# A change to a kernel

A Trainium2 kernel in raw Bass. Each change is traced through the code before it is run; then its result is given, and at the end why.

## The inputs

The reference program's inputs, by name, type and shape:

~~~text
L0_attn_x: float32 [2, 2048, 256]
L0_attn_ln1_w: float32 [256]
L0_attn_ln1_b: float32 [256]
L0_attn_ln2_w: float32 [256]
L0_attn_ln2_b: float32 [256]
L0_attn_in_proj_w: float32 [1024, 256]
L0_attn_conv_w: float32 [512, 1, 4]
L0_attn_conv_b: float32 [512]
L0_attn_x_proj_w: float32 [160, 512]
L0_attn_dt_proj_w: float32 [512, 128]
L0_attn_dt_proj_b: float32 [512]
L0_attn_A_log: float32 [512, 16]
L0_attn_D_skip: float32 [512]
L0_attn_out_proj_w: float32 [256, 512]
L0_attn_ff_proj_w: float32 [1024, 256]
L0_attn_ff_out_w: float32 [256, 512]
L0_ffn_router_w: float32 [256, 8]
L0_ffn_Wa: float32 [8, 256, 128]
L0_ffn_Wb: float32 [8, 128, 256]
~~~

## The kernel

This version passes the check below. Parts that the changes do not touch are left out, as marked.

~~~python
import math
from contextlib import ExitStack
import concourse.bass as bass
from concourse import mybir
B, L, DM, DI, S, TAPS, DTR, HID = 2, 2048, 256, 512, 16, 4, 128, 1024
NE, RANK = 8, 128
P = 128
T = 256
SUB = T // P
KM = DM // P
NJ = DI // P
NC = L // T
G = 4
NG = S // G
RINGG = 2
RA = 4
RC = 4
RX = 2
HALVES = 2
PAIR = NJ // HALVES
FILLS = S * HALVES
BANKS_BX = 3
F1 = HID // 2 // P
EPS = 1e-5
NORM_FLOOR = 1e-12
LIFT = 20
ONE_PASS_SUM = True
C_CONVW, C_CONVB, C_DTB, C_DSKIP, C_ALOG = 0, NJ * TAPS, NJ * TAPS + NJ, NJ * TAPS + 2 * NJ, NJ * TAPS + 3 * NJ
C_LN1W = C_ALOG + NJ * S
C_LN1B, C_LN2W, C_LN2B = C_LN1W + KM, C_LN1W + 2 * KM, C_LN1W + 3 * KM
NPAR = C_LN1W + 4 * KM
IN_UNITS = ["uT", "x0", "x1"]
DT_UNITS = ["low", "dt0", "dt1", "BT", "z0", "z1", "UT0", "UT1"]
BACK_UNITS = ["YG0", "YG1", "op", "vT", "G0", "G1", "A0", "A1", "fo", "xeT"]
TAIL_UNITS = ["rt", "cT", "wa0", "wa1", "wa2", "wa3", "wb"]
LINKS_IN = 1
LINKS_BACK = 2
LINKS_TAIL = 10
def count(per_step, step, k):
    c, b = step
    value = c * (2 * per_step) + (per_step * b + k)
    return max(value, 0) if isinstance(value, int) else value
def is_first(step):
    return isinstance(step[0], int) and step == (0, 0)
def is_last(step):
    return isinstance(step[0], int) and step == (NC - 1, B - 1)
def prev(step):
    c, b = step
    return (c, 0) if b else (c - 1, 1)
def bx_bank(fill):
    return fill % BANKS_BX
def bx_before(fill):
    return fill - BANKS_BX if fill >= BANKS_BX else (30, 31, 29)[fill] - FILLS
def h_slot(s):
    return s % 3 if s < S - 1 else 1
def h_before(s):
    if s == S - 1:
        return S - 3
    return s - 3 if s >= 3 else (12, 15, 14)[s] - S
def drive(eng, enter, ready, main, back, tail):
    def iteration(t, k, n, r, e):
        for s in range(S):
            if n:
                main(s, n, 0)
            if t:
                tail(s, t)
            if k:
                back(s, k)
            if r:
                ready(s, r)
            if e:
                enter(s, e)
            if n:
                main(s, n, 1)
    iteration(None, None, None, None, (0, 0))
    iteration(None, None, None, (0, 0), (0, 1))
    iteration(None, None, (0, 0), (0, 1), (1, 0))
    iteration(None, (0, 0), (0, 1), (1, 0), (1, 1))
    iteration((0, 0), (0, 1), (1, 0), (1, 1), (2, 0))
    iteration((0, 1), (1, 0), (1, 1), (2, 0), (2, 1))
    with eng.Fori(2, NC - 1) as c:
        iteration((c - 1, 0), (c - 1, 1), (c, 0), (c, 1), (c + 1, 0))
        iteration((c - 1, 1), (c, 0), (c, 1), (c + 1, 0), (c + 1, 1))
    iteration((NC - 2, 0), (NC - 2, 1), (NC - 1, 0), (NC - 1, 1), None)
    iteration((NC - 2, 1), (NC - 1, 0), (NC - 1, 1), None, None)
    iteration((NC - 1, 0), (NC - 1, 1), None, None, None)
    iteration((NC - 1, 1), None, None, None, None)
def mamba_moe(nc, x, params, w_in, w_x, w_dt, w_out, w_ff, w_fo, w_a, w_b, w_r, bc_scratch, cw_scratch, out):
    f32 = mybir.dt.float32
    ALU = mybir.AluOpType
    ACT = mybir.ActivationFunctionType
    X = mybir.AxisListType.X
# ... lines 93 to 95 left out
    with ctx:
        def sb(name, shape):
            return ctx.enter_context(nc.sbuf_tensor(name, shape, f32))
        def sem(name):
            return ctx.enter_context(nc.semaphore(name))
# ... lines 101 to 139 left out
        BT = sb("BT", [P, B, SUB, S])
        uTs = sb("uTs", [P, B, SUB, DI])
        sz = sb("sz", [P, B, SUB, DI])
        bxT = sb("bxT", [P, RX, SUB, DI])
        bC = sb("bC", [P, RINGG, G, T])
        dA = sb("dA", [P, RA, NJ, T])
        h = sb("h", [P, 3, NJ, T])
        hC = sb("hC", [P, RC, NJ, T])
        state = sb("state", [P, B, NJ, S])
        xb = sb("xb", [P, SUB, DM])
# ... lines 150 to 166 left out
        rden = sb("rden", [P, SUB])
        cw = sb("cw", [P, SUB, NE])
        cT = sb("cT", [NE, T])
        cbc = sb("cbc", [P, NE, T])
        u = sp_l
        hg = yg
        def pairs(half):
            return nx[:, half, 0:SUB * NE * NE].rearrange("p (j e f) -> p j e f", j=SUB, e=NE)
        gt, eq = pairs(0), pairs(1)
        psx = [ctx.enter_context(nc.psum_tensor(f"psx{i}", [P, PAIR, T], f32)) for i in range(BANKS_BX)]
        psy = [ctx.enter_context(nc.psum_tensor(f"psy{i}", [P, DI], f32)) for i in range(SUB)]
        psf = ctx.enter_context(nc.psum_tensor("psf", [P, 2, T], f32))
        psb = ctx.enter_context(nc.psum_tensor("psb", [P, 2, T], f32))
        pst = ctx.enter_context(nc.psum_tensor("pst", [P, 2, T], f32))
        loaded = {k: sem(f"loaded_{k}") for k in ("par", "in", "x", "dt", "out", "ff", "fo", "a", "b", "r")}
        ident_zero, ident_ready, skip_ready = sem("ident_zero"), sem("ident_ready"), sem("skip_ready")
        earlier_one, earlier_ready = sem("earlier_one"), sem("earlier_ready")
        consts_ready, state_zero, halo_zero = sem("consts_ready"), sem("state_zero"), sem("halo_zero")
        a_exp, a_ready, ln_one_ready = sem("a_exp"), sem("a_ready"), sem("ln_one_ready")
        filled_in, filled_dt, filled_back, filled_tail = (sem("filled_in"), sem("filled_dt"), sem("filled_back"),
                                                          sem("filled_tail"))
        xf_loaded, xb_loaded, xk_copied = sem("xf_loaded"), sem("xb_loaded"), sem("xk_copied")
        stats = [sem(f"stats{k}") for k in range(3)]
        lnv_done = [sem(f"lnv_done{k}") for k in range(4)]
        rstd_done = [sem(f"rstd_done{k}") for k in range(4)]
        var2_done = sem("var2_done")
        xn_done, un_done, uT_done = sem("xn_done"), sem("un_done"), sem("uT_done")
        halo_set, halo_kept, xm_done = sem("halo_set"), sem("halo_kept"), sem("xm_done")
        tap0_done, conv_tap, xc_done = sem("tap0_done"), sem("conv_tap"), sem("xc_done")
        low_done, bc_done, bc_stored = sem("low_done"), sem("bc_done"), sem("bc_stored")
        c_loaded = [sem(f"c_loaded{i}") for i in range(RINGG)]
        relu_done, sp_exp, sp_ln = sem("relu_done"), sem("sp_exp"), sem("sp_ln")
        sp_fix, sp_rest, dt_done, u_done = sem("sp_fix"), sem("sp_rest"), sem("dt_done"), sem("u_done")
        BT_done, uTs_done, z_copied, sz_done = sem("BT_done"), sem("uTs_done"), sem("z_copied"), sem("sz_done")
        bxT_done, bx_filled = sem("bxT_done"), sem("bx_filled")
        exp_done, scan_done, state_saved = sem("exp_done"), sem("scan_done"), sem("state_saved")
        hc_done, skip_added, y_summed = sem("hc_done"), sem("skip_added"), sem("y_summed")
        yg_done, yg_moved = sem("yg_done"), sem("yg_moved")
        x1_done, x1x_done, vn_done, vT_done = sem("x1_done"), sem("x1x_done"), sem("vn_done"), sem("vT_done")
        gate_done, hg_done = sem("gate_done"), sem("hg_done")
        x2_done, xe_done, eT_done = sem("x2_done"), sem("xe_done"), sem("eT_done")
        nrm_done, lnn_done, rn_done = sem("nrm_done"), sem("lnn_done"), sem("rn_done")
        lg_done, lgm_done, pr_done = sem("lg_done"), sem("lgm_done"), sem("pr_done")
        cw_done, cT_done, cw_stored, cbc_loaded = sem("cw_done"), sem("cT_done"), sem("cw_stored"), sem("cbc_loaded")
        hE_done, fin_done, out_stored = sem("hE_done"), sem("fin_done"), sem("out_stored")
        in_chain, back_chain, tail_chain = sem("in_chain"), sem("back_chain"), sem("tail_chain")
        def pcol(col):
            return par[:, col:col + 1]
        def in_fill(name, m):
            return count(len(IN_UNITS), m, IN_UNITS.index(name) + 1)
        def dt_fill(name, m):
            return count(len(DT_UNITS), m, DT_UNITS.index(name) + 1)
        def back_fill(name, m):
            return count(len(BACK_UNITS), m, BACK_UNITS.index(name) + 1)
        def tail_fill(name, m):
            return count(len(TAIL_UNITS), m, TAIL_UNITS.index(name) + 1)
        block = ctx.enter_context(nc.Block())
        @block.sync
        def _(sp):
            def flat(w):
                return w[:, :, :].rearrange("p k m -> p (k m)") if len(w.shape) == 3 else w[:, :]
            def value(v):
                if not isinstance(v, int):
                    sp.compute_val(v)
                return v
            def load_x(m):
                copied = value(count(1, m, 0))
                sp.wait_ge(xn_done, copied)
                sp.dma_start(xf[:, :, :], x_v[m[0], m[1]]).then_inc(xf_loaded, 16)
            sp.dma_start(par[:, :], params).then_inc(loaded["par"], 16)
            load_x((0, 0))
            for key, dst, src in (("in", w_in_sb, w_in), ("x", w_x_sb, w_x), ("dt", w_dt_sb, w_dt)):
                sp.dma_start(flat(dst), src).then_inc(loaded[key], 16)
            late = [("out", w_out_sb, w_out), ("ff", w_ff_sb, w_ff), ("fo", w_fo_sb, w_fo), ("r", w_r_sb, w_r),
                    ("a", w_a_sb, w_a), ("b", w_b_sb, w_b)]
            def load_c(m, g, multiplied):
                sp.wait_ge(hc_done, multiplied)
                sp.dma_start(bC[:, g % RINGG], bc_scratch[m[1]][g * G:(g + 1) * G, :].partition_broadcast(P)
                             ).then_inc(c_loaded[g % RINGG], 16)
            def enter(s, m):
                if s == 0 and not is_first(m):
                    load_x(m)
                if s == 15 and is_first(m):
                    for key, dst, src in late:
                        sp.dma_start(flat(dst), src).then_inc(loaded[key], 16)
            def ready(s, m):
                if s == 2:
                    spread, made = value(count(16 * NG // RINGG, m, -16 * NG // RINGG)), value(count(1, m, 1))
                    for i in range(RINGG):
                        sp.wait_ge(c_loaded[i], spread)
                    sp.wait_ge(bc_done, made)
                    sp.dma_start(bc_scratch[m[1]], bc[S:2 * S, :]).then_inc(bc_stored, 16)
                if s == 8:
                    gone, made = value(count(1, m, -1)), value(count(1, m, 1))
                    sp.wait_ge(x1_done, gone)
                    sp.wait_ge(xn_done, made)
                    sp.dma_start(xk[:, m[1]], xn[:, m[1]]).then_inc(xk_copied, 16)
                if s == 13:
                    stored = value(count(16, m, 16))
                    multiplied = value(count(S, m, G * (1 - RINGG)))
                    sp.wait_ge(bc_stored, stored)
                    load_c(m, 0, multiplied)
            def main(s, n, part):
                if part == 0 and s in (0, 4, 8):
                    load_c(n, 1 + s // 4, value(count(S, n, G * (2 + s // 4 - RINGG))))
            def back(s, m):
                if s == 1:
                    added = value(count(1, m, 0))
                    sp.wait_ge(x2_done, added)
                    sp.dma_start(xb[:, :, :], x_v[m[0], m[1]]).then_inc(xb_loaded, 16)
            def tail(s, m):
                if s == 6:
                    spread, made = value(count(16, m, 0)), value(count(1, m, 1))
                    stored, weighed = value(count(16, m, 16)), value(count(len(TAIL_UNITS), m, 0))
                    sp.wait_ge(cbc_loaded, spread)
                    sp.wait_ge(cT_done, made)
                    sp.dma_start(cw_scratch, cT[:, :]).then_inc(cw_stored, 16)
                    sp.wait_ge(cw_stored, stored)
                    sp.wait_ge(filled_tail, weighed)
                    sp.dma_start(cbc[:, :, :], cw_scratch.partition_broadcast(P)).then_inc(cbc_loaded, 16)
                if s == 14:
                    sp.wait_ge(loaded["par"], 16)
                    done = value(count(1, m, 1))
                    sp.wait_ge(fin_done, done)
                    sp.dma_start(out_v[m[0], m[1]], x2[:, m[1]]).then_inc(out_stored, 16)
            drive(sp, enter, ready, main, back, tail)
            sp.wait_ge(out_stored, 16 * B * NC)
        @block.gpsimd
        def _(pool):
            nc.gpsimd.memset(ident[:, :], 0.0).then_inc(ident_zero, 1)
            pool.wait_ge(ident_zero, 1)
            nc.gpsimd.affine_select(out=ident[:, :], in_=ident[:, :], compare_op=ALU.not_equal, fill=1.0,
                                    base=0, pattern=[[-1, P]], channel_multiplier=1).then_inc(ident_ready, 1)
            nc.gpsimd.memset(earlier[:, :, :], 1.0).then_inc(earlier_one, 1)
            pool.wait_ge(earlier_one, 1)
            nc.gpsimd.affine_select(out=earlier[:, :, :], in_=earlier[:, :, :], compare_op=ALU.is_gt, fill=0.0,
                                    base=0, pattern=[[1, NE], [-1, NE]], channel_multiplier=0
                                    ).then_inc(earlier_ready, 1)
            nc.gpsimd.memset(state[:, :, :, :], 0.0).then_inc(state_zero, 1)
            nc.gpsimd.memset(halo[:, :, :, :], 0.0).then_inc(halo_zero, 1)
            pool.wait_ge(ident_ready, 1)
            pool.wait_ge(loaded["par"], 16)
            for j in range(NJ):
                last = nc.gpsimd.tensor_scalar(skip[:, j, :], ident[:, :], pcol(C_DSKIP + j), None, ALU.mult)
            last.then_inc(skip_ready, 1)
            def value(v):
                if not isinstance(v, int):
                    pool.compute_val(v)
                return v
            def normalise(k, dst, src, done):
                for j in range(SUB):
                    last = nc.gpsimd.tensor_scalar(dst[:, j, :], src[:, j, :], mv[k][:, j, 0:1],
                                                   rstd[k + 1][:, j:j + 1], ALU.subtract, ALU.mult)
                last.then_inc(done, 1)
            def enter(s, m):
                b = m[1]
                if s == 2:
                    copied, scaled = value(count(16, m, -16)), value(count(1, m, 1))
                    pool.wait_ge(ident_ready, 1)
                    pool.wait_ge(xk_copied, copied)
                    pool.wait_ge(rstd_done[0], scaled)
                    for j in range(SUB):
                        last = nc.gpsimd.tensor_scalar(xn[:, b, j, :], xf[:, j, :], mv[0][:, j, 0:1],
                                                       rstd[0][:, j:j + 1], ALU.subtract, ALU.mult)
                    last.then_inc(xn_done, 1)
                    turned = value(count(len(IN_UNITS), m, 1 - len(IN_UNITS)))
                    pool.wait_ge(ident_ready, 1)
                    pool.wait_ge(filled_in, turned)
                    pool.wait_ge(rstd_done[1], scaled)
                    pool.wait_ge(xn_done, scaled)
                    for j in range(SUB):
                        last = nc.gpsimd.tensor_scalar(un[:, j, :], xn[:, b, j, :], rstd[1][:, j:j + 1], None, ALU.mult)
                    last.then_inc(un_done, 1)
            def ready(s, m):
                b = m[1]
                if s == 5:
                    pool.wait_ge(sp_fix, count(1, m, 1))
                    nc.gpsimd.tensor_tensor(sp_l[:, :, :], sp_l[:, :, :], sp_e[:, :, :], ALU.subtract
                                            ).then_inc(sp_rest, 1)
                    pool.wait_ge(relu_done, count(2, m, 2))
                    pool.wait_ge(sp_rest, count(1, m, 1))
                    nc.gpsimd.tensor_tensor(dt[:, b], dt[:, b], sp_l[:, :, :], ALU.add).then_inc(dt_done, 1)
                if s == 6:
                    pool.wait_ge(dt_done, count(1, m, 1))
                    pool.wait_ge(xc_done, count(1, m, 1))
                    nc.gpsimd.tensor_tensor(u[:, :, :], dt[:, b], xc[:, b], ALU.mult).then_inc(u_done, 1)
                if s in (14, 15):
                    weigh_u(s - 14, m)
            def weigh_u(s, n):
                turned = value(count(FILLS, n, HALVES * (s - RX + 1)))
                if s == 0:
                    tokens, inputs = value(count(1, n, 1)), value(count(2, n, 2))
                pool.wait_ge(ident_ready, 1)
                if s == 0:
                    pool.wait_ge(BT_done, tokens)
                    pool.wait_ge(uTs_done, inputs)
                pool.wait_ge(bx_filled, turned)
                for j in range(SUB):
                    last = nc.gpsimd.tensor_scalar(bxT[:, s % RX, j, :], uTs[:, n[1], j, :], BT[:, n[1], j, s:s + 1],
                                                   None, ALU.mult)
                last.then_inc(bxT_done, 1)
            def main(s, n, part):
                if part == 0 and s + 2 < S:
                    weigh_u(s + 2, n)
                if part == 1:
                    g = s // G
                    pool.wait_ge(scan_done, count(FILLS, n, HALVES * (s + 1)))
                    if s % G == 0:
                        pool.wait_ge(c_loaded[g % RINGG], count(16 * NG // RINGG, n, 16 * (g // RINGG + 1)))
                    pool.wait_ge(y_summed, count(S, n, s + 1 - RC))
                    nc.gpsimd.tensor_tensor(hC[:, s % RC], h[:, h_slot(s)],
                                            bC[:, g % RINGG, s % G:s % G + 1, :].to_broadcast([P, NJ, T]),
                                            ALU.mult).then_inc(hc_done, 1)
            def back(s, m):
                if s == 6:
                    pool.wait_ge(xb_loaded, count(16, m, 16))
                    pool.wait_ge(x1_done, count(1, m, 1))
                    nc.gpsimd.tensor_tensor(xb[:, :, :], x1[:, :, :], xb[:, :, :], ALU.add).then_inc(x1x_done, 1)
                    weighed, scaled = value(count(1, m, 0)), value(count(1, m, 1))
                    pool.wait_ge(ident_ready, 1)
                    pool.wait_ge(cw_done, weighed)
                    pool.wait_ge(rstd_done[2], scaled)
                    normalise(1, nx, x1, vn_done)
                if s == 14:
                    turned, scaled = value(back_fill("vT", m)), value(count(1, m, 1))
                    pool.wait_ge(ident_ready, 1)
                    pool.wait_ge(filled_back, turned)
                    pool.wait_ge(rstd_done[3], scaled)
                    normalise(2, nx, x2[:, m[1]], xe_done)
            drive(pool, enter, ready, main, back, lambda s, m: None)
        @block.scalar
        def _(act):
            def use_log_exp():
                nc.scalar.preload_act_table_set("natural_log_exp_and_others")
            act.wait_ge(loaded["par"], 16)
            act.wait_ge(consts_ready, 3)
            nc.scalar.preload_act_table_set("natural_log")
            nc.scalar.activation(ln_one[:, :], one_c[:, :], ACT.Ln).then_inc(ln_one_ready, 1)
            use_log_exp()
            nc.scalar.activation(neg_a[:, :, :], par[:, C_ALOG:C_ALOG + NJ * S].rearrange("p (j s) -> p j s", s=S),
                                 ACT.Exp).then_inc(a_exp, 1)
            def inv_std(k, var, m):
                nc.scalar.activation(lnv[k][:, :], var, ACT.Ln, bias=eps_c[:, :]).then_inc(lnv_done[k], 1)
                act.wait_ge(lnv_done[k], count(1, m, 1))
                return nc.scalar.activation(rstd[k][:, :], lnv[k][:, :], ACT.Exp, scale=-0.5)
            def enter(s, m):
                b = m[1]
                if s == 1:
                    act.wait_ge(stats[0], count(1, m, 1))
                    inv_std(0, mv[0][:, :, 1], m)
                    nc.scalar.activation(ivar[:, :], lnv[0][:, :], ACT.Exp, scale=-1.0).then_inc(rstd_done[0], 1)
                    act.wait_ge(rstd_done[0], count(1, m, 1))
                    for j in range(SUB):
                        last = nc.scalar.activation(var2[:, j:j + 1], mv[0][:, j, 1:2], ACT.Identity,
                                                    scale=ivar[:, j:j + 1])
                    last.then_inc(var2_done, 1)
                    act.wait_ge(var2_done, count(1, m, 1))
                    inv_std(1, var2[:, :], m).then_inc(rstd_done[1], 1)
                if s == 3:
                    act.wait_ge(filled_in, in_fill("uT", m))
                    for k in range(KM):
                        last = nc.scalar.activation(uT[:, b, k, :], psf[:, k, :], ACT.Identity, scale=pcol(C_LN1W + k),
                                                    bias=pcol(C_LN1B + k))
                    last.then_inc(uT_done, 1)
                if s == 4:
                    if is_first(m):
                        act.wait_ge(halo_zero, 1)
                    act.wait_ge(conv_tap, count(NJ * (TAPS - 1), m, 0))
                    nc.scalar.activation(xm[:, :, 0:TAPS - 1], halo[:, b], ACT.Copy).then_inc(halo_set, 1)
                if s in (4, 5):
                    i = s - 4
                    act.wait_ge(filled_in, in_fill(f"x{i}", m))
                    for k in range(2):
                        j = 2 * i + k
                        nc.scalar.activation(acc[:, j, :], psf[:, k, :], ACT.Identity,
                                             scale=pcol(C_CONVW + j * TAPS + TAPS - 1), bias=pcol(C_CONVB + j)
                                             ).then_inc(tap0_done, 1)
                    nc.scalar.activation(xm[:, 2 * i:2 * i + 2, TAPS - 1:], psf[:, :, :], ACT.Copy).then_inc(xm_done, 1)
                if s == 6:
                    act.wait_ge(xm_done, count(2, m, 2))
                    act.wait_ge(halo_set, count(1, m, 1))
                    nc.scalar.activation(halo[:, b], xm[:, :, T:T + TAPS - 1], ACT.Copy).then_inc(halo_kept, 1)
                if s == 9:
                    act.wait_ge(skip_added, count(1, m, -1))
                    act.wait_ge(conv_tap, count(NJ * (TAPS - 1), m, NJ * (TAPS - 1)))
                    nc.scalar.activation(xc[:, b, :, :], acc[:, :, :], ACT.Silu).then_inc(xc_done, 1)
                    if isinstance(m[0], int) and m[0] == 0:
                        use_log_exp()
            def ready(s, m):
# ... lines 456 to 502 left out
            def decay(s, n):
                if s == 0:
                    act.wait_ge(dt_done, count(1, n, 1))
                    if is_first(n):
                        act.wait_ge(a_ready, 1)
                act.wait_ge(scan_done, count(FILLS, n, HALVES * (s + 1 - RA)))
                for j in range(NJ):
                    last = nc.scalar.activation(dA[:, s % RA, j, :], dt[:, n[1], j, :], ACT.Exp,
                                                scale=neg_a[:, j, s:s + 1])
                last.then_inc(exp_done, 1)
            def keep_state(s, n):
                act.wait_ge(scan_done, count(FILLS, n, HALVES * (s + 1)))
                nc.scalar.activation(state[:, n[1], :, s:s + 1], h[:, h_slot(s), :, T - 1:T], ACT.Copy
                                     ).then_inc(state_saved, 1)
            def gate(i, m):
                act.wait_ge(filled_back, back_fill(f"G{i}", m))
                nc.scalar.activation(hg[:, 2 * i:2 * i + 2, :], psb[:, :, :], ACT.Silu).then_inc(gate_done, 1)
            def main(s, n, part):
                if part == 0 and s > 0:
                    keep_state(s - 1, n)
                if part == 1:
                    if s == 9:
                        if not is_first(n):
                            gate(1, prev(n))
                        use_log_exp()
                    if s + 2 < S:
                        decay(s + 2, n)
            def back(s, m):
                if s == 0:
                    keep_state(S - 1, m)
                if s in (3, 4):
                    i = s - 3
                    act.wait_ge(filled_back, back_fill(f"YG{i}", m))
                    nc.scalar.activation(yg[:, 2 * i:2 * i + 2, :], (psb, pst)[i][:, :, :], ACT.Copy).then_inc(yg_moved, 1)
                if s == 6:
                    act.wait_ge(stats[1], count(1, m, 1))
                    inv_std(2, mv[1][:, :, 1], m).then_inc(rstd_done[2], 1)
                if s == 7:
                    act.wait_ge(filled_back, back_fill("vT", m))
                    for k in range(KM):
                        last = nc.scalar.activation(nT[:, k, :], psb[:, k, :], ACT.Identity, scale=pcol(C_LN2W + k),
                                                    bias=pcol(C_LN2B + k))
                    last.then_inc(vT_done, 1)
                if s == 9:
                    gate(0, m)
                    if is_last(m):
                        gate(1, m)
                        use_log_exp()
                if s == 14:
                    act.wait_ge(stats[2], count(1, m, 1))
                    inv_std(3, mv[2][:, :, 1], m).then_inc(rstd_done[3], 1)
                if s == 15:
                    act.wait_ge(filled_back, back_fill("xeT", m))
                    act.wait_ge(filled_tail, count(len(TAIL_UNITS), m, 0))
                    nc.scalar.activation(eT[:, :, :], pst[:, :, :], ACT.Copy).then_inc(eT_done, 1)
# ... lines 558 to 572 left out
        def _(dve):
# ... lines 574 to 578 left out
            dve.wait_ge(a_exp, 1)
            nc.vector.tensor_scalar(neg_a[:, :, :], neg_a[:, :, :], -1.0, None, ALU.mult).then_inc(a_ready, 1)
            dve.wait_ge(state_zero, 1)
            links = {"in": 0, "back": 0, "tail": 0}
            chains = {"in": (in_chain, LINKS_IN), "back": (back_chain, LINKS_BACK), "tail": (tail_chain, LINKS_TAIL)}
            def link(which, m, ins):
                chain, per = chains[which]
                links[which] = links[which] % per + 1
                ins.then_inc(chain, 1)
                dve.wait_ge(chain, count(per, m, links[which]))
            def norm_stats(k, src, which, m):
                for j in range(SUB):
                    last = nc.vector.bn_stats(bn[k][:, j, :], src[:, j, :])
                link(which, m, last)
                nc.vector.memset(pause[:, :], 0.0)
                for j in range(SUB):
                    last = nc.vector.bn_aggr(mv[k][:, j, :], bn[k][:, j, :])
                last.then_inc(stats[k], 1)
            def conv_at(tap, j):
                return (tap - 1) * NJ + j
            def enter(s, m):
                if s == 0:
                    dve.wait_ge(un_done, count(1, m, 0))
                    dve.wait_ge(xf_loaded, count(16, m, 16))
                    norm_stats(0, xf, "in", m)
                if s in (6, 7, 8):
                    tap = s - 5
                    k = TAPS - 1 - tap
                    for j in range(NJ):
                        if tap == 1:
                            dve.wait_ge(xm_done, count(2, m, j // 2 + 1))
                            dve.wait_ge(halo_set, count(1, m, 1))
                            dve.wait_ge(tap0_done, count(NJ, m, j + 1))
                        else:
                            dve.wait_ge(conv_tap, count(NJ * (TAPS - 1), m, conv_at(tap - 1, j) + 1))
                        nc.vector.scalar_tensor_tensor(out=acc[:, j, :], in0=xm[:, j, k:k + T],
                                                       scalar=pcol(C_CONVW + j * TAPS + k), in1=acc[:, j, :],
                                                       op0=ALU.mult, op1=ALU.add).then_inc(conv_tap, 1)
            def ready(s, m):
                if s == 4:
                    dve.wait_ge(sp_ln, count(1, m, 1))
                    nc.vector.scalar_tensor_tensor(out=sp_l[:, :, :], in0=sp_l[:, :, :], scalar=ln_one[:, :],
                                                   in1=sp_e[:, :, :], op0=ALU.subtract, op1=ALU.add)
                    nc.vector.tensor_scalar(sp_e[:, :, :], sp_e[:, :, :], 1.0, -1.0, ALU.add, ALU.add
                                            ).then_inc(sp_fix, 1)
            def main(s, n, part):
                b, r = n[1], h_slot(s)
                if part == 1:
                    dve.wait_ge(exp_done, count(S, n, s + 1))
                    dve.wait_ge(hc_done, count(S, n, h_before(s) + 1))
                    dve.wait_ge(state_saved, count(S, n, h_before(s) + 1))
                    for i in range(HALVES):
                        fill = HALVES * s + i
                        dve.wait_ge(bx_filled, count(FILLS, n, fill + 1))
                        for k in range(PAIR):
                            j = PAIR * i + k
                            last = nc.vector.tensor_tensor_scan(h[:, r, j, :], dA[:, s % RA, j, :],
                                                                psx[bx_bank(fill)][:, k, :], state[:, b, j, s:s + 1],
                                                                ALU.mult, ALU.add)
                        last.then_inc(scan_done, 1)
            def back(s, m):
                b = m[1]
                if s == 2:
                    dve.wait_ge(y_summed, count(S, m, S))
                    dve.wait_ge(sz_done, count(1, m, 1))
                    for j in range(SUB):
                        nc.vector.tensor_tensor(ygt[:, j, :], psy[j][:, :], sz[:, b, j, :], ALU.mult).then_inc(yg_done, 1)
                if s == 5:
                    dve.wait_ge(filled_back, back_fill("op", m))
                    dve.wait_ge(xk_copied, count(16, m, 16))
                    nc.vector.tensor_tensor(x1[:, :, :], xk[:, b], psb[:, :, :], ALU.add).then_inc(x1_done, 1)
                    dve.wait_ge(x1_done, count(1, m, 1))
                    norm_stats(1, x1, "back", m)
                if s in (11, 12):
                    i = s - 11
                    dve.wait_ge(gate_done, count(2, m, i + 1))
                    dve.wait_ge(filled_back, back_fill(f"A{i}", m))
                    nc.vector.tensor_tensor(hg[:, 2 * i:2 * i + 2, :], hg[:, 2 * i:2 * i + 2, :], psb[:, :, :],
                                            ALU.mult).then_inc(hg_done, 1)
                if s == 13:
                    dve.wait_ge(filled_back, back_fill("fo", m))
                    dve.wait_ge(x1x_done, count(1, m, 1))
                    dve.wait_ge(out_stored, count(16, m, -16))
                    nc.vector.tensor_tensor(x2[:, b], xb[:, :, :], psb[:, :, :], ALU.add).then_inc(x2_done, 1)
                    dve.wait_ge(x2_done, count(1, m, 1))
                    norm_stats(2, x2[:, b], "back", m)
            def tail(s, m):
                b = m[1]
                if s == 0:
                    dve.wait_ge(rstd_done[3], count(1, m, 1))
                    link("tail", m, nc.vector.scalar_tensor_tensor(out=nrm[:, 0, :], in0=mv[2][:, :, 1],
                                                                   scalar=float(DM), in1=rstd[3][:, :], op0=ALU.mult,
                                                                   op1=ALU.mult))
                    link("tail", m, nc.vector.tensor_tensor(nrm[:, 1, :], nrm[:, 0, :], rstd[3][:, :], ALU.mult))
                    nc.vector.tensor_scalar(nrm[:, 2, :], nrm[:, 1, :], NORM_FLOOR * NORM_FLOOR, None, ALU.max
                                            ).then_inc(nrm_done, 1)
                if s == 2:
                    dve.wait_ge(filled_tail, tail_fill("rt", m))
                    dve.wait_ge(rn_done, count(1, m, 1))
                    for j in range(SUB):
                        last = nc.vector.tensor_scalar(lg[:, j, :], pst[:, 0, j * NE:(j + 1) * NE], rn[:, j:j + 1], None,
                                                       ALU.mult)
                    last.then_inc(lg_done, 1)
                    dve.wait_ge(lg_done, count(1, m, 1))
                    link("tail", m, nc.vector.reduce_max(mx[:, :], lg[:, :, :], X))
                    nc.vector.tensor_tensor(lgm[:, :, :], lg[:, :, :], mx[:, :].unsqueeze(2).to_broadcast([P, SUB, NE]),
                                            ALU.subtract).then_inc(lgm_done, 1)
                if s == 3:
                    dve.wait_ge(pr_done, count(1, m, 1))
                    p_j = pr[:, :, :].unsqueeze(2).to_broadcast([P, SUB, NE, NE])
                    p_e = pr[:, :, :].unsqueeze(3).to_broadcast([P, SUB, NE, NE])
                    nc.vector.tensor_tensor(gt, p_j, p_e, ALU.is_gt)
                    link("tail", m, nc.vector.tensor_tensor(eq, p_j, p_e, ALU.is_equal))
                    if is_first(m):
                        dve.wait_ge(earlier_ready, 1)
                    link("tail", m, nc.vector.tensor_tensor(eq, eq,
                                                            earlier[:, :, :].unsqueeze(1).to_broadcast([P, SUB, NE, NE]),
                                                            ALU.mult))
                    link("tail", m, nc.vector.tensor_tensor(gt, gt, eq, ALU.add))
                    link("tail", m, nc.vector.reduce_sum(rank[:, :, :], gt, X))
                if s == 4:
                    link("tail", m, nc.vector.scalar_tensor_tensor(out=psel[:, :, :], in0=rank[:, :, :], scalar=1.5,
                                                                   in1=pr[:, :, :], op0=ALU.is_lt, op1=ALU.mult))
                    link("tail", m, nc.vector.reduce_sum(den[:, :], psel[:, :, :], X))
                    link("tail", m, nc.vector.reciprocal(rden[:, :], den[:, :]))
                    dve.wait_ge(filled_tail, count(len(TAIL_UNITS), m, 0))
                    nc.vector.tensor_tensor(cw[:, :, :], psel[:, :, :], rden[:, :].unsqueeze(2).to_broadcast([P, SUB, NE]),
                                            ALU.mult).then_inc(cw_done, 1)
                if s in (8, 9, 10, 11):
                    i = s - 8
# ... lines 709 to 711 left out
                    nc.vector.tensor_tensor(cbc[:, 2 * i:2 * i + 2, :], cbc[:, 2 * i:2 * i + 2, :], pst[:, :, :],
                                            ALU.mult).then_inc(hE_done, 1)
                if s == 14:
                    dve.wait_ge(filled_tail, tail_fill("wb", m))
# ... lines 716 to 718 left out
        def _(pe):
            mm = nc.tensor.matmul
            pe.wait_ge(ident_ready, 1)
            def value(v):
                if not isinstance(v, int):
                    pe.compute_val(v)
                return v
            def transposes(dst, src):
                for k in range(KM):
                    for j in range(SUB):
                        last = nc.tensor.transpose(dst[:, k, j * P:(j + 1) * P], src[:, j, k * P:(k + 1) * P], ident[:, :])
                return last
            def project(dst, w, rhs, kt, cols):
                for i, c in enumerate(cols):
                    for k in range(kt):
                        last = mm(dst[:, i, :], w[:, k, c:c + P], rhs[:, k, :], start=k == 0, stop=k == kt - 1)
                return last
            def project_tokens(dst, lhs, w, kt, halves=range(SUB)):
                for j in halves:
                    for k in range(kt):
                        last = mm(dst[:, j, :], lhs[:, k, j * P:(j + 1) * P], w[:, k, :], start=k == 0, stop=k == kt - 1)
                return last
            def first(m, key):
                if is_first(m):
                    pe.wait_ge(loaded[key], 16)
            def enter(s, m):
                b = m[1]
                if s == 3:
                    pe.wait_ge(relu_done, count(2, m, 0))
                    pe.wait_ge(un_done, count(1, m, 1))
                    transposes(psf, un).then_inc(filled_in, 1)
                if s == 4:
                    first(m, "in")
                    pe.wait_ge(uT_done, count(1, m, 1))
                    project(psf, w_in_sb, uT[:, b], KM, [0, P]).then_inc(filled_in, 1)
                if s == 5:
                    pe.wait_ge(xm_done, count(2, m, 1))
                    project(psf, w_in_sb, uT[:, b], KM, [2 * P, 3 * P]).then_inc(filled_in, 1)
            def ready(s, m):
# ... lines 758 to 776 left out
                if s == 6:
                    moved = value(count(2, m, 2 if is_last(m) else 4))
                    pe.wait_ge(ident_ready, 1)
                    pe.wait_ge(relu_done if is_last(m) else xm_done, moved)
                    for j in range(SUB):
                        last = nc.tensor.transpose(psf[:, 0, j * S:(j + 1) * S], bc[0:S, j * P:(j + 1) * P], ident[0:S, 0:S])
# ... lines 783 to 799 left out
            def step_sizes(i):
                for k in range(2):
                    j = 2 * i + k
                    last = mm(psf[:, k, :], w_dt_sb[:, j * P:(j + 1) * P], low[:, :], start=True, stop=True)
                return last
            def gate_inputs(j, b):
                for k in range(KM):
                    last = mm(psf[:, :, :].rearrange("p k t -> p (k t)"), uT[:, b, k, j * P:(j + 1) * P],
                              w_in_sb[:, k, DI:2 * DI], start=k == 0, stop=k == KM - 1)
                return last
            def turn_u(j):
                flat = psf[:, :, :].rearrange("p k t -> p (k t)")
                for i in range(NJ):
                    last = nc.tensor.transpose(flat[:, i * P:(i + 1) * P], u[:, i, j * P:(j + 1) * P], ident[:, :])
                return last
            def fill_bx(s, i, n):
                fill = HALVES * s + i
                if i == 0:
                    pe.wait_ge(bxT_done, count(S, n, s + 1))
                pe.wait_ge(scan_done, count(FILLS, n, bx_before(fill) + 1))
                for k in range(PAIR):
                    c = (PAIR * i + k) * P
                    for j in range(SUB):
                        last = nc.tensor.transpose(psx[bx_bank(fill)][:, k, j * P:(j + 1) * P],
                                                   bxT[:, s % RX, j, c:c + P], ident[:, :])
                last.then_inc(bx_filled, 1)
            def add_skip(n):
                if is_first(n):
                    pe.wait_ge(skip_ready, 1)
                pe.wait_ge(yg_done, count(2, n, 0))
                for j in range(SUB):
                    for i in range(NJ):
                        last = mm(psy[j][:, i * P:(i + 1) * P], xc[:, n[1], i, j * P:(j + 1) * P], skip[:, i, :],
                                  start=i == 0, stop=False, skip_group_check=True)
                last.then_inc(skip_added, 1)
            def sum_states(s, n):
                pe.wait_ge(hc_done, count(S, n, s + 1))
                for j in range(SUB):
                    for i in range(NJ):
                        last = mm(psy[j][:, i * P:(i + 1) * P], hC[:, s % RC, i, j * P:(j + 1) * P], ident[:, :],
                                  is_transpose=ONE_PASS_SUM, start=False, stop=s == S - 1, skip_group_check=True)
                last.then_inc(y_summed, 1)
            def main(s, n, part):
                if s + 1 < S:
                    fill_bx(s + 1, part, n)
                if part == 1:
                    if s == 2:
                        add_skip(n)
                    if s >= 2:
                        sum_states(s - 2, n)
            def back(s, m):
                if s in (0, 1):
                    sum_states(S - 2 + s, m)
                if s == 3:
                    pe.wait_ge(x2_done, count(1, m, 0))
                    pe.wait_ge(yg_done, count(2, m, 2))
                    turn_y(0, psb).then_inc(filled_back, 1)
                    pe.wait_ge(lg_done, count(1, m, 0))
                    turn_y(1, pst).then_inc(filled_back, 1)
                if s == 4:
                    first(m, "out")
                    pe.wait_ge(yg_moved, count(2, m, 2))
                    project_tokens(psb, yg, w_out_sb, NJ).then_inc(filled_back, 1)
                if s == 7:
                    pe.wait_ge(x1_done, count(1, m, 1))
                    pe.wait_ge(vn_done, count(1, m, 1))
                    transposes(psb, nx).then_inc(filled_back, 1)
                if s == 8:
                    first(m, "ff")
                    pe.wait_ge(vT_done, count(1, m, 1))
                    project(psb, w_ff_sb, nT, KM, [HID // 2, HID // 2 + P]).then_inc(filled_back, 1)
                if s == 9:
                    pe.wait_ge(gate_done, count(2, m, 1))
                    project(psb, w_ff_sb, nT, KM, [HID // 2 + 2 * P, HID // 2 + 3 * P]).then_inc(filled_back, 1)
                if s == 10:
                    pe.wait_ge(gate_done, count(2, m, 2))
                    project(psb, w_ff_sb, nT, KM, [0, P]).then_inc(filled_back, 1)
                if s == 11:
                    pe.wait_ge(hg_done, count(2, m, 1))
                    project(psb, w_ff_sb, nT, KM, [2 * P, 3 * P]).then_inc(filled_back, 1)
                if s == 12:
                    first(m, "fo")
                    pe.wait_ge(hg_done, count(2, m, 2))
                    project_tokens(psb, hg, w_fo_sb, F1).then_inc(filled_back, 1)
                if s == 15:
                    pe.wait_ge(fin_done, count(1, m, 0))
                    pe.wait_ge(xe_done, count(1, m, 1))
                    transposes(pst, nx).then_inc(filled_back, 1)
            def turn_y(i, dst):
                for k in range(2):
                    c = (2 * i + k) * P
                    for j in range(SUB):
                        last = nc.tensor.transpose(dst[:, k, j * P:(j + 1) * P], ygt[:, j, c:c + P], ident[:, :])
                return last
            def tail(s, m):
# ... lines 895 to 902 left out
                if s == 5:
                    if not is_last(m):
                        pe.wait_ge(yg_moved, count(2, m, 4))
                    pe.wait_ge(cw_done, count(1, m, 1))
# ... lines 907 to 909 left out
                if s in (7, 8, 9, 10):
                    i = s - 7
                    first(m, "a")
                    if i == 0:
                        pe.wait_ge(cT_done, count(1, m, 1))
                    else:
                        pe.wait_ge(hE_done, count(NE // 2, m, i))
                    project(pst, w_a_sb, eT, KM, [2 * i * RANK, (2 * i + 1) * RANK]).then_inc(filled_tail, 1)
# ... lines 918 to 924 left out
def kernel(**inputs):
# ... lines 926 to 928 left out
    def get(name):
        return np.asarray(inputs[name])
    def tiles(w):
        k, m = w.shape
        return np.ascontiguousarray(w.reshape(k // P, P, m).transpose(1, 0, 2).reshape(P, -1))
    def columns(v):
        return tiles(v.reshape(v.shape[0], -1))
# ... lines 936 to 955 left out
    aps = {k: nc.dram_tensor(f"in_{k}", a.shape, f32, kind="ExternalInput").ap() for k, a in arrays.items()}
    bc_scratch = [nc.dram_tensor(f"bc_scratch{i}", (S, T), f32, kind="Internal").ap() for i in range(B)]
    cw_scratch = nc.dram_tensor("cw_scratch", (NE, T), f32, kind="Internal").ap()
    out = nc.dram_tensor("out_0", (B, L, DM), f32, kind="ExternalOutput").ap()
# ... lines 960 to 964 left out
~~~

## The check

Each version is built for the chip and then run in the instruction-level simulator with its race detector on. The run must end, and the outputs must be finite and agree with the reference within bounds. A version can fail by a data race, a semaphore race, a deadlock, NaN or inf, wrong values, a read of memory that it has not written, or a refusal by the build. The simulator fills memory that was never written with NaN and refuses most reads of bytes that still belong to an earlier tile. The race detector takes semaphore waits and drains, with what follows from them, as order. Queue order serves between TensorE's matmuls and transposes, except in the row-tile case below; on another engine it does not order a compute instruction's write after an earlier compute instruction's read, whatever the distance. It also counts as data races, when nothing orders them, two engines on one PSUM bank and 32-partition quadrant, reads included; two matmuls from different row tiles of one tiling mode into one bank and quadrant; and two Pool instructions in which different Q7 cores both read or both write the same 16 partitions, the cores being counted from each operand's start partition. A wait on an engine's compute instruction covers its earlier compute instructions. Most reads of SBUF or PSUM bytes last written under another tensor's name are refused, padding included.

## Change 1, to the kernel above

~~~diff
--- before.py
+++ after.py
@@ -24,6 +24,7 @@
 EPS = 1e-5
 NORM_FLOOR = 1e-12
 LIFT = 20
+DVE_STATES = (3, 7, 11, 15)
 ONE_PASS_SUM = True
 C_CONVW, C_CONVB, C_DTB, C_DSKIP, C_ALOG = 0, NJ * TAPS, NJ * TAPS + NJ, NJ * TAPS + 2 * NJ, NJ * TAPS + 3 * NJ
 C_LN1W = C_ALOG + NJ * S
@@ -51,6 +52,9 @@
     return fill % BANKS_BX
 def bx_before(fill):
     return fill - BANKS_BX if fill >= BANKS_BX else (30, 31, 29)[fill] - FILLS
+def weighed(s):
+    on_dve = sum(k <= s for k in DVE_STATES)
+    return s + 1 - on_dve, on_dve
 def h_slot(s):
     return s % 3 if s < S - 1 else 1
 def h_before(s):
@@ -200,7 +204,8 @@
         BT_done, uTs_done, z_copied, sz_done = sem("BT_done"), sem("uTs_done"), sem("z_copied"), sem("sz_done")
         bxT_done, bx_filled = sem("bxT_done"), sem("bx_filled")
         exp_done, scan_done, state_saved = sem("exp_done"), sem("scan_done"), sem("state_saved")
-        hc_done, skip_added, y_summed = sem("hc_done"), sem("skip_added"), sem("y_summed")
+        hc_pool, hc_dve = sem("hc_pool"), sem("hc_dve")
+        skip_added, y_summed = sem("skip_added"), sem("y_summed")
         yg_done, yg_moved = sem("yg_done"), sem("yg_moved")
         x1_done, x1x_done, vn_done, vT_done = sem("x1_done"), sem("x1x_done"), sem("vn_done"), sem("vT_done")
         gate_done, hg_done = sem("gate_done"), sem("hg_done")
@@ -239,8 +244,9 @@
                 sp.dma_start(flat(dst), src).then_inc(loaded[key], 16)
             late = [("out", w_out_sb, w_out), ("ff", w_ff_sb, w_ff), ("fo", w_fo_sb, w_fo), ("r", w_r_sb, w_r),
                     ("a", w_a_sb, w_a), ("b", w_b_sb, w_b)]
-            def load_c(m, g, multiplied):
-                sp.wait_ge(hc_done, multiplied)
+            def load_c(m, g, by_dve, by_pool):
+                sp.wait_ge(hc_dve, by_dve)
+                sp.wait_ge(hc_pool, by_pool)
                 sp.dma_start(bC[:, g % RINGG], bc_scratch[m[1]][g * G:(g + 1) * G, :].partition_broadcast(P)
                              ).then_inc(c_loaded[g % RINGG], 16)
             def enter(s, m):
@@ -263,12 +269,13 @@
                     sp.dma_start(xk[:, m[1]], xn[:, m[1]]).then_inc(xk_copied, 16)
                 if s == 13:
                     stored = value(count(16, m, 16))
-                    multiplied = value(count(S, m, G * (1 - RINGG)))
+                    by_dve, by_pool = value(count(NG, m, 1 - RINGG)), value(count(S - NG, m, (G - 1) * (1 - RINGG)))
                     sp.wait_ge(bc_stored, stored)
-                    load_c(m, 0, multiplied)
+                    load_c(m, 0, by_dve, by_pool)
             def main(s, n, part):
                 if part == 0 and s in (0, 4, 8):
-                    load_c(n, 1 + s // 4, value(count(S, n, G * (2 + s // 4 - RINGG))))
+                    load_c(n, 1 + s // 4, value(count(NG, n, 2 + s // 4 - RINGG)),
+                           value(count(S - NG, n, (G - 1) * (2 + s // 4 - RINGG))))
             def back(s, m):
                 if s == 1:
                     added = value(count(1, m, 0))
@@ -368,7 +375,7 @@
             def main(s, n, part):
                 if part == 0 and s + 2 < S:
                     weigh_u(s + 2, n)
-                if part == 1:
+                if part == 1 and s not in DVE_STATES:
                     g = s // G
                     pool.wait_ge(scan_done, count(FILLS, n, HALVES * (s + 1)))
                     if s % G == 0:
@@ -376,7 +383,7 @@
                     pool.wait_ge(y_summed, count(S, n, s + 1 - RC))
                     nc.gpsimd.tensor_tensor(hC[:, s % RC], h[:, h_slot(s)],
                                             bC[:, g % RINGG, s % G:s % G + 1, :].to_broadcast([P, NJ, T]),
-                                            ALU.mult).then_inc(hc_done, 1)
+                                            ALU.mult).then_inc(hc_pool, 1)
             def back(s, m):
                 if s == 6:
                     pool.wait_ge(xb_loaded, count(16, m, 16))
@@ -625,7 +632,9 @@
                 b, r = n[1], h_slot(s)
                 if part == 1:
                     dve.wait_ge(exp_done, count(S, n, s + 1))
-                    dve.wait_ge(hc_done, count(S, n, h_before(s) + 1))
+                    by_pool, by_dve = weighed(h_before(s) % S)
+                    dve.wait_ge(hc_pool, count(S - NG, n, by_pool - (0 if h_before(s) >= 0 else S - NG)))
+                    dve.wait_ge(hc_dve, count(NG, n, by_dve - (0 if h_before(s) >= 0 else NG)))
                     dve.wait_ge(state_saved, count(S, n, h_before(s) + 1))
                     for i in range(HALVES):
                         fill = HALVES * s + i
@@ -636,6 +645,16 @@
                                                                 psx[bx_bank(fill)][:, k, :], state[:, b, j, s:s + 1],
                                                                 ALU.mult, ALU.add)
                         last.then_inc(scan_done, 1)
+                    if s in DVE_STATES:
+                        weigh_h(s, n)
+            def weigh_h(s, n):
+                g = s // G
+                dve.wait_ge(scan_done, count(FILLS, n, HALVES * (s + 1)))
+                dve.wait_ge(c_loaded[g % RINGG], count(16 * NG // RINGG, n, 16 * (g // RINGG + 1)))
+                dve.wait_ge(y_summed, count(S, n, s + 1 - RC))
+                nc.vector.tensor_tensor(hC[:, s % RC], h[:, h_slot(s)],
+                                        bC[:, g % RINGG, s % G:s % G + 1, :].to_broadcast([P, NJ, T]),
+                                        ALU.mult).then_inc(hc_dve, 1)
             def back(s, m):
                 b = m[1]
                 if s == 2:
@@ -833,7 +852,11 @@
                                   start=i == 0, stop=False, skip_group_check=True)
                 last.then_inc(skip_added, 1)
             def sum_states(s, n):
-                pe.wait_ge(hc_done, count(S, n, s + 1))
+                by_pool, by_dve = weighed(s)
+                if s in DVE_STATES:
+                    pe.wait_ge(hc_dve, count(NG, n, by_dve))
+                else:
+                    pe.wait_ge(hc_pool, count(S - NG, n, by_pool))
                 for j in range(SUB):
                     for i in range(NJ):
                         last = mm(psy[j][:, i * P:(i + 1) * P], hC[:, s % RC, i, j * P:(j + 1) * P], ident[:, :],
~~~

### Trace

1. The diff in order.
- `DVE_STATES = (3, 7, 11, 15)`: new constant.
- `weighed(s)`: returns the number of Pool states and of DVE states up to and including s.
- `hc_done` becomes `hc_pool` and `hc_dve`.
- SP `load_c` waits on both; callers in `ready` (s == 13) and `main` (s 0, 4, 8) pass two counts. Buffer bC, 2 slots.
- Pool `main` skips states 3, 7, 11, 15 and increments `hc_pool`. Buffers hC, h, bC.
- DVE `main` waits on both semaphores before reusing a slot of h.
- `weigh_h` on DVE: reads h and bC, writes hC, increments `hc_dve`.
- PE `sum_states` waits on the semaphore of the engine that made the state.

2. Names. Printed uses of `hc_done` were the declaration, `load_c`, Pool `main`, DVE `main` and `sum_states`, and all are replaced. The name `weighed` is also a local in SP `tail` and Pool `back`, but neither calls the function. DVE `main` and PE `sum_states` do not assign it. `weigh_h` stands below `main`, which calls it, but `main` is called only from `drive`. The listed semaphores total about 101, under the 256 on the core that the Trainium skill's overview page gives, of which some are reserved.

3. Counts of `weighed`. s = 0 gives (1, 0); s = 3 gives (3, 1); s = 12 gives (10, 3); s = 14 gives (12, 3); s = 15 gives (12, 4). Per step Pool makes 12 = `S - NG` and DVE makes 4 = `NG`, which matches the multipliers.

4. Does the slot of h stay guarded? Slots are s % 3, with 15 in slot 1.
- s = 0: `h_before` is -4, modulo 16 is 12, waits are 10 - 12 = -2 and 3 - 4 = -1. Ten Pool products and three DVE products of the previous step cover state 12.
- s = 1: -1 becomes 15, waits 0 and 0: everything of the previous step, including DVE's state 15.
- s = 2: -2 becomes 14, waits 0 and -1. Twelve Pool products include 14.
- s = 6: state 3, waits 3 and 1; the DVE read of h[0] is covered by `hc_dve`.
- s = 10: state 7, waits 6 and 2. s = 14: state 11, waits 9 and 3.
- s = 15: state 13, waits 11 and 3; Pool's eleventh product is 13.
Each overwrite follows an explicit completion wait, so DVE queue order is not relied upon. In the first step the negative values clamp to 0.

5. `weigh_h` reads what the scans just wrote on DVE. `dve.wait_ge(scan_done, count(FILLS, n, HALVES * (s + 1)))` asks for 8 at s = 3 and 32 at s = 15, both halves. The read after write is therefore ordered by a semaphore, as the Trainium skill's Vector engine page requires. ACT's `keep_state` only reads h beside it.

6. hC. Slot s % 4 is 3 for all four DVE states, so slot 3 has DVE as its only writer and slots 0 to 2 only Pool. The write at s = 7 waits `y_summed` 4, whose last increment is state 3 leaving slot 3. At s = 3 the wait is 0 relative, which is all of the previous step, state 15 included. PE at state 3 waits `hc_dve` 1, at 15 waits 4; at state 4 it waits `hc_pool` 4, which is Pool's states 0, 1, 2, 4. Right bytes, right producer.

7. bC. Group g is loaded once groups 0 to g - 2 are finished. At `main` s = 4 (g = 2) the waits are `hc_dve` 1 and `hc_pool` 3: states 3 and 0 to 2. At s = 8 they are 2 and 6. At s = 0 they are 0 and 0, the whole previous step. `ready` s = 13 for the next step asks -1 and -3: 3 of 4 and 9 of 12, so group 2 is done, the last user of slot 0. DVE waits `c_loaded` itself: 16 on slot 0 at s = 3, 16 on slot 1 at 7, 32 at 11, 32 at 15.

8. Could a DVE wait on `c_loaded` be met by mixed increments? The following load on slot 0 after group 0 is gated by `hc_dve` 1, incremented after that wait. Slot 1's group 3 needs `hc_dve` 2, and the next step's loads need 3 and 4. Only one DMA per slot semaphore is in flight. `hc_pool` and `hc_dve` each have one incrementing engine.

9. Does DVE now close a cycle? The new `y_summed` wait at s = 7 needs `sum_states(3)`, which PE issues in `main(5)` part 1, ahead of `fill_bx(7, ...)` in `main(6)`. Scan 7 already waited `bx_filled` for state 7. At s = 3 the need is state 15 of the previous step, issued in PE `back(1)`, before `fill_bx(3, ...)` in `main(2)`. At 15 the need is state 11, in `main(13)`, before `fill_bx(15, ...)`.

10. `c_loaded` for liveness: scan 3 already needed Pool's state 0, which needed group 0; scan 7 needed state 4 (group 1); scan 11 needed state 8 (group 2); scan 15 needed state 13 (group 3). PE's wait for `hc_dve` 1 comes in `main(5)`, while `weigh_h(3)` depends on PE only up to the fills of state 3. SP at s = 4 waits for the same product, and its c data was loaded an iteration earlier. All of these point backwards.

11. Which orders went with the removed Pool products? Pool loses its `scan_done` and `y_summed` waits at 3, 7, 11, 15. Its next writes carry their own: `weigh_u` waits `bx_filled`, xn waits `xk_copied`, un waits `filled_in`, hC waits `y_summed`. In the other direction, waiting for Pool's product 6 rather than 7 drops only `weigh_u(9)` from the coverage, and at 15 only the next step's `weigh_u(1)`. The `enter`, `back` and `ready` work at 2, 5, 6 and 14 precedes products 2, 5, 6 and 14. PE waits `bxT_done` for every `weigh_u`, so bxT, BT and uTs keep their ordering chain.

12. Legality. The DVE operands are f32 in SBUF from partition 0: h [128, 4, 256], bC broadcast over 4, output [128, 4, 256]. Both inputs start in quadrant 0, so the Vector page's two-quadrant hang does not arise. Broadcast inputs to DVE `tensor_tensor` already exist in `tail`. SP gains a few computed counts; the builder's register room for them cannot be formed from the printed lines.

13. Partly hidden: ACT `ready`, PE `ready`, parts of the `tail` functions and `kernel`. A hidden access that leaned on the old coverage cannot be examined.

14. Weighing. No fault follows from the printed lines. The riskiest new access is DVE's read of h and bC in `weigh_h`, with h overwritten three states later and bC refilled by SP. It is closed by `dve.wait_ge(hc_dve, count(NG, n, by_dve - (0 if h_before(s) >= 0 else NG)))` and `sp.wait_ge(hc_dve, by_dve)`. The forecast is a pass.

Verdict before the run: it passes the check (chance of passing: 90 in 100).

### Result

The version passed the check. It also gave the right result on a Trainium2 chip.

## Why change 1 passed

A near version failed with a data race:

~~~text
RaceCondition: Single-core race (core 0)
WRITE(bC) without proper synchronization with prior op READ(bC) which is Pool instruction #36, but this WRITE is only synchronized with Pool instructions through #35. The current op is SDMA packets on HWDGE queue of SP (qSPDynamicHW) engines 0,1,2,3,4,5,6,7,8,9,10,11,12,13,14,15 (#18 on engine 0).
Prior Instruction I-456 :  PL TensorTensor wait:S[y_summed]>=0 out=[dt.float32@hC_set+1024:[[4096, 128], [1, 1024]]] in=[dt.float32@h_set+1024:[[3072, 128], [1, 1024]], dt.float32@bC_set+256:[[2048, 128], [0, 4], [1, 256]]] op=AluOpType.mult  update:S[hc_pool]++1
[cut]
~~~

From that version to this one:

~~~diff
--- before.py
+++ after.py
@@ -245,6 +245,7 @@
             late = [("out", w_out_sb, w_out), ("ff", w_ff_sb, w_ff), ("fo", w_fo_sb, w_fo), ("r", w_r_sb, w_r),
                     ("a", w_a_sb, w_a), ("b", w_b_sb, w_b)]
-            def load_c(m, g, multiplied):
-                sp.wait_ge(hc_dve, multiplied)
+            def load_c(m, g, by_dve, by_pool):
+                sp.wait_ge(hc_dve, by_dve)
+                sp.wait_ge(hc_pool, by_pool)
                 sp.dma_start(bC[:, g % RINGG], bc_scratch[m[1]][g * G:(g + 1) * G, :].partition_broadcast(P)
                              ).then_inc(c_loaded[g % RINGG], 16)
@@ -269,10 +270,11 @@
                 if s == 13:
                     stored = value(count(16, m, 16))
-                    multiplied = value(count(NG, m, 1 - RINGG))
+                    by_dve, by_pool = value(count(NG, m, 1 - RINGG)), value(count(S - NG, m, (G - 1) * (1 - RINGG)))
                     sp.wait_ge(bc_stored, stored)
-                    load_c(m, 0, multiplied)
+                    load_c(m, 0, by_dve, by_pool)
             def main(s, n, part):
                 if part == 0 and s in (0, 4, 8):
-                    load_c(n, 1 + s // 4, value(count(NG, n, 2 + s // 4 - RINGG)))
+                    load_c(n, 1 + s // 4, value(count(NG, n, 2 + s // 4 - RINGG)),
+                           value(count(S - NG, n, (G - 1) * (2 + s // 4 - RINGG))))
             def back(s, m):
                 if s == 1:
~~~

The easiest place to break is the refill of `bC`. Slot 0 holds group 0 (states 0 to 3) and then group 2. Pool reads states 0 to 2, and DVE reads state 3. The load of group 2 at `s == 4` must therefore follow both readers. `sp.wait_ge(hc_dve, by_dve)` asks for 1, and `sp.wait_ge(hc_pool, by_pool)` asks for 3.

The near version kept only the `hc_dve` wait. Its message gives a WRITE of `bC` against READ(bC) by Pool #36, which waits `y_summed>=0`, reads `bC_set+256` and writes `hC_set+1024`. Those offsets and that wait fit the first step's state 1 product. The refill is likely the load of group 2.

DVE's state 3 product does not imply Pool's state 1. Scan 3 waits for `h_before(3)`, state 0, and for its fill, which follows `weigh_u(3)`. On Pool `weigh_u(3)` stands just before product 1, which agrees with order reaching only #35.

The rule is in the message: the write needs order after each earlier read. The added Pool counts are 0, 3 and 6 within a step and -3 for the next step's group 0. They cover Pool's products up to state 14 of the previous step, then 2, 6 and 10; the `hc_dve` counts cover DVE's states 15, 3, 7 and 11. The original kernel had one Pool producer and one `hc_done` count. A chip run of the near version: not run.

The trace in hindsight. The forecast was right. Step 7 decided it: it recounted both waits of `load_c` (0 and 0, 1 and 3, 2 and 6, -1 and -3).

One statement in step 14 is false for one state: "with h overwritten three states later". State 15 lies in slot 1, which state 1 of the next step rewrites two states later; `hc_dve` at relative 0 guards it, as step 4 says.

Step 14 quoted only the `hc_dve` wait for `bC`, a wait which the near version also had; the `hc_pool` wait is the one that it lacked.

The pass settles step 12's doubt about register room and step 13's doubt about left-out accesses, as far as the check and the one chip run reach.

To carry over. When the readers of a shared buffer are split between two engines, check that each refill waits for the last read of both. One engine's count proves the other's reads only as far as its own waits reach.
